# A change to a kernel

A Trainium2 kernel in raw Bass. Each change is traced through the code before it is run; then its result is given, and at the end why.

## The inputs

From the reference program:

~~~python
kernel_name = 'mk_conv_attn_hybrid_d4_conv_nhwc128_r2_65a61b'
~~~

The reference program's inputs, by name, type and shape:

~~~text
x: float32 [2, 32, 32, 64]
L0_conv_w_in: float32 [256, 64]
L0_conv_conv_w: float32 [128, 1, 3, 3]
L0_conv_conv_b: float32 [128]
L0_conv_x_proj_w: float32 [4, 40, 128]
L0_conv_dt_w: float32 [4, 128, 8]
L0_conv_dt_b: float32 [4, 128]
L0_conv_A_logs: float32 [512, 16]
L0_conv_Ds: float32 [512]
L0_conv_ln_w: float32 [128]
L0_conv_ln_b: float32 [128]
L0_conv_w_out: float32 [64, 128]
L1_conv_Wf: float32 [64, 64]
L1_conv_bf: float32 [64]
L1_conv_Wi: float32 [64, 64]
L1_conv_bi: float32 [64]
L1_conv_Wd: float32 [64, 64]
L1_conv_bd: float32 [64]
L1_conv_A_real: float32 [32, 7, 7]
L1_conv_A_imag: float32 [32, 7, 7]
L1_conv_B_real: float32 [32, 7, 7]
L1_conv_B_imag: float32 [32, 7, 7]
L2_attn_w_in: float32 [384, 64]
L2_attn_w_out: float32 [64, 128]
L2_attn_b_out: float32 [64]
L2_attn_ln_w: float32 [64]
L2_ffn_router_w: float32 [64, 8]
L2_ffn_router_b: float32 [8]
L2_ffn_expert_w: float32 [8, 64, 64]
L2_ffn_expert_b: float32 [8, 64]
L3_attn_v_matrix: float32 [4, 8, 1, 64, 64]
L3_attn_q_matrix: float32 [4, 8, 1, 64, 64]
L3_ffn_sigma: float32 [16]
L3_ffn_phi: float32 [2048, 16]
L3_ffn_M_u: float32 [4, 3, 64, 64]
L3_ffn_M_phi_plus: float32 [4, 16, 64, 64]
L3_ffn_M_phi_minus: float32 [4, 16, 64, 64]
L3_ffn_log_weights: float32 [4]
L3_ffn_gumbel: float32 [4]
~~~

## The kernel

This version passes the check below. Parts that the changes do not touch are left out, as marked.

~~~python
from contextlib import ExitStack
import numpy as np
import concourse.bass as bass
from concourse import mybir
F32 = mybir.dt.float32
F32R = mybir.dt.float32r
ALU = mybir.AluOpType
ACT = mybir.ActivationFunctionType
AX = mybir.AxisListType
ADD, SUB, MUL, MAX, MIN = ALU.add, ALU.subtract, ALU.mult, ALU.max, ALU.min
P = 128
B, H, W, C = 2, 32, 32, 64
L = H * W
HALF = L // 2
DI, NS, RANK = 128, 16, 8
DIRS = (1, 2, 3, 0)
ND = len(DIRS)
GROUPS = DI // (P // NS)
UNITS = ND * B * GROUPS
PER = B * GROUPS
C2 = C // 2
KK = 49
HEADS, DH = 4, 32
TILES = 8
UN = TILES * B
E = 8
LAYERS, LH = 4, 8
KF = 16
TAPS = 3
TOE = 2 * HALF + 1
SPANS = ((0, 64), (64, 128), (128, 256), (256, 512))
LOG_RATE_MAX, STEP_MIN = 69.0, 1e-28
_o = 0
CONST = {}
# ... lines 35 to 38 left out
NCONST = _o
V_CONVB, V_D, V_LNW, V_LNB, V_BF, V_BI, V_BD, V_BOUT, NVEC = 0, 1, 5, 6, 7, 9, 11, 13, 14
R_LNW, R_RB, R_LW, R_GU, NROW = 0, 64, 72, 76, 80
STEPS = {
# ... lines 43 to 50 left out
def wait(engine, sem, value):
    if isinstance(value, int) and value <= 0:
        return
    engine.wait_ge(sem, value)
def program(nc, x_cm, consts, vec, rows, sel_c, w_in, conv_w, w_dt, w_bc, par, w_out, w_gate, ab, dft,
            w_qv, w_k, w_attn, w_router, w_expert, b_expert, v_t, q_t, phi, sigma, m_phi, m_u, out):
    with ExitStack() as ctx:
        def sb(name, shape, dtype=F32):
            return ctx.enter_context(nc.sbuf_tensor(name, shape, dtype))
        sems = {}
        def sig(name):
            if name not in sems:
                sems[name] = ctx.enter_context(nc.semaphore(name))
            return sems[name]
        steps_made = {engine: 0 for engine in STEPS}
        def step_of(name):
            return next((engine, names.index(name) + 1) for engine, names in STEPS.items() if name in names)
        def reach(name):
            engine, value = step_of(name)
            steps_made[engine] += 1
            assert steps_made[engine] == value, name
            return sig(engine + "_steps")
        def after(name):
            engine, value = step_of(name)
            return sig(engine + "_steps"), value
        ps = ctx.enter_context(nc.psum_tensor("ps", [P, 8, HALF], F32))
        def banks(a, n=2):
            return ps[:, a:a + n, :].rearrange("p a n -> p (a n)")
# ... lines 79 to 85 left out
        def con(name):
            return cst[:, CONST[name][0]:CONST[name][1]]
# ... lines 88 to 93 left out
        AREA = 36 * L + KF
        area = sb("area", [P, AREA])
        cut = [0]
        def take(n):
            a = cut[0]
            cut[0] += n
            assert cut[0] <= AREA, cut
            return area[:, a:a + n]
        xs = take(B * 4 * L).rearrange("p (b k n) -> p b k n", b=B, k=4)
# ... lines 103 to 107 left out
        tz, ta, te, tw = take(L), take(L), take(L), take(L)
        ysum = (tz, ta)
        tu = tok[:].rearrange("p j n -> p (j n)")
        high = lambda t: t.bitcast(F32R)
# ... lines 112 to 177 left out
        phi_dram = nc.dram_tensor("phi_scaled", [2 * KF, 640], F32)
        def chainer(engine, sem):
            count = [0]
            def link(ins, hold=True):
                count[0] += 1
                ins.then_inc(sem, 1)
                if hold:
                    engine.wait_ge(sem, count[0])
            return link
        HEAD = 8
        def scan_loop(engine, slot):
            for s in range(HEAD):
                slot(0, s)
            with engine.Fori(0, ND - 1) as k:
                for s in range(HEAD, PER):
                    slot(k, s)
                for s in range(HEAD):
                    slot(k + 1, s)
            for s in range(HEAD, PER):
                slot(ND - 1, s)
        def split_slot(k, s):
            b, i = divmod(s, GROUPS)
            return B * k + b, b, i
        def following(k, b):
            return (k, 1) if b == 0 else (k + 1, 0)
        def ends(k, b):
            return isinstance(k, int) and k == ND - 1 and b == B - 1
        def image_half(u):
            b, h = divmod(u, 2)
            return b, h, slice(h * HALF, (h + 1) * HALF)
        def in_image_order(b, d, h):
            if d == 1:
                return xs[:, b, 1, ::-1][:, h * HALF:(h + 1) * HALF]
            grid = xs[:, b, d, :].rearrange("p (w h) -> p h w", w=W)
            if d == 2:
                grid = grid[:, ::-1, ::-1]
            return grid[:, 16 * h:16 * h + 16, :]
        def steps_pair(i):
            return banks((0, 6)[i % 2])
        centered_bank = (4, 5, 2, 3)
        var_bank = (0, 1, 4, 5)
        POOL_COLS = 160
        def recurrence(engine, link, cols):
            def pairs(t):
                return t.rearrange("p (r n) -> p r n", r=2)[:, :, cols]
# ... lines 223 to 225 left out
            def both(t):
                return t.unsqueeze(1).broadcast_to([P, 2, width])
            def tt(out, a, b, op, hold=True):
                link(engine.tensor_tensor(out, a, b, op), hold)
# ... lines 230 to 233 left out
            if engine is nc.vector:
                engine.wait_ge(sig("gates_out"), 1)
                for half_r in range(2):
                    ins = engine.tensor_scalar(sp_r[:, half_r * HALF:(half_r + 1) * HALF], ps[:, 4 + half_r, :],
                                               vecs[:, V_BD + half_r:V_BD + half_r + 1], 0.0, ADD, MAX)
                ins.then_inc(sig("relu_out"), 1)
            engine.wait_ge(sig("relu_out"), 1)
# ... lines 241 to 263 left out
        def units(t):
            return t.rearrange("p (u c) -> p u c", u=UN)
        def over(t, n):
            return t.unsqueeze(2).broadcast_to([P, t.shape[1], n])
        tok_flat = tok[:].rearrange("p j n -> p (j n)")
        st_sum, st_var, st_rstd, st_dif = (small[:, a:a + UN] for a in (64, 80, 96, 112))
        bn = small[:, 256:352].rearrange("p (u s) -> p u s", u=UN)
        def norm_dve(dve, link, n, src, dst):
            for u in range(UN):
                ins = dve.bn_stats(bn[:, u, :], units(src)[:, u, :])
            link(ins)
            dve.tensor_tensor(st_sum, bn[:, :, 1], bn[:, :, 4], ADD)
            link(dve.tensor_tensor(st_dif, bn[:, :, 1], bn[:, :, 4], SUB), False)
            link(dve.tensor_tensor(st_var, bn[:, :, 2], bn[:, :, 5], ADD))
            link(dve.tensor_tensor(st_dif, st_dif, st_dif, MUL))
            dve.scalar_tensor_tensor(st_var, st_dif, C / 4, st_var, MUL, ADD).then_inc(sig("norm_var"), 1)
            link(dve.scalar_tensor_tensor(units(ln_c), over(st_sum, C), -0.5, units(src), MUL, ADD))
            dve.wait_ge(sig("norm_rstd"), n)
            dve.tensor_tensor(units(dst), units(ln_c), over(st_rstd, C), MUL).then_inc(sig("normed"), 1)
        def norm_act(act, link, n):
            act.wait_ge(sig("norm_var"), n)
            link(act.activation(st_rstd, st_var, ACT.Ln, bias=eps5[:], scale=1.0 / C))
            act.activation(st_rstd, st_rstd, ACT.Exp, scale=-0.5).then_inc(sig("norm_rstd"), 1)
        def filtered(engine, k, a, s):
            wait(engine, sig("convolved"), 2 * k + s + 1)
            if s == 0 and (not isinstance(k, int) or k >= 2):
                engine.wait_ge(sig("mixed"), k - 1)
            b = 0 if engine is nc.scalar else 1
            dst, src = filt[64 * s:64 * s + 64, a, b, :], banks(2 + 2 * s)[64 * b:64 * b + 64]
            if b == 0:
                engine.activation(dst, src, ACT.Copy).then_inc(sig("filtered_0"), 1)
            else:
                engine.tensor_copy(dst, src).then_inc(sig("filtered_1"), 1)
        def filter_loop(engine, split_rows):
            def pair_of(k0, more):
                for a in range(2):
                    for s in range(2):
                        filtered(engine, k0 + a, a, s)
                    if more:
                        split_rows(k0 + 2 + a, a)
            pair_of(0, True)
            with engine.Fori(1, KF // 2 - 1) as pair:
                pair_of(2 * pair, True)
            pair_of(KF - 2, False)
        def copy_g(engine, l, copy, src):
            b = 0 if engine is nc.vector else 1
            engine.wait_ge(sig("g_done"), l + 1)
            own = slice(64 * b, 64 * b + 64)
            extra = () if b == 0 else (ACT.Copy,)
            for row in range(2):
                at = slice(64 * row, 64 * row + 64)
                copy(g_two[at, b, at], src[own, own], *extra)
            copy(g_sb[own, own], src[own, own], *extra).then_inc(sig(f"g_ready_{b}"), 1)
        def back(engine):
            engine.wait_ge(sig("mixed"), KF)
            h = 0 if engine is nc.scalar else 1
            dst = y_back[:, h * HALF:(h + 1) * HALF].rearrange("p (g n) -> p g n", n=P)[:, :, ::-1]
            src = ps[:, h, :].rearrange("p (g n) -> p g n", n=P)
            if h == 0:
                engine.activation(dst, src, ACT.Copy).then_inc(sig("back_0"), 1)
            else:
                engine.tensor_copy(dst, src).then_inc(sig("back_1"), 1)
        block = ctx.enter_context(nc.Block())
        @block.sync
        def _(sp):
            def load(name, dst, src):
                sp.dma_start(dst, src).then_inc(sig(name), 16)
# ... lines 331 to 349 left out
            def restack(n, b):
                for what, (ready, parts) in enumerate((("delta_split", (ta, te)), ("u_split", (tu, tw)))):
                    wait(sp, sig(ready), n + 1)
                    if what == 0:
                        wait(sp, sig("steps_spread"), GROUPS * (n - 1))
                    for part, src in enumerate(parts):
                        for half in range(2):
                            sp.dma_start(stack[64 * part:64 * part + 64, b, what, half, :].bitcast(F32),
                                         src[64 * half:64 * half + 64]).then_inc(sig("stacked"), 16)
# ... lines 359 to 372 left out
            load("token_weights_in", b_exp_sb, b_expert)
            sp.wait_ge(sig("m_added"), 4)
            load("ar_in", ar_in, m_u)
            sp.wait_ge(*after("attn_done"))
            sp.wait_ge(sig("phi_out"), 16)
            for odd, cols in ((0, HALF), (1, HALF + 1)):
                src = bass.AP(phi_dram, 640 * odd + 1 - odd, [[1, P], [2 * 640, KF], [1, cols]])
                sp.dma_start(toep[:, :, odd * HALF:odd * HALF + cols], src).then_inc(sig("toep_in"), 16)
            for h in range(2):
                sp.wait_ge(sig("out_ready"), h + 1)
                sp.dma_start(out[:, h * HALF:(h + 1) * HALF], fin[:, h * HALF:(h + 1) * HALF]).then_inc(sig("stored"), 16)
            sp.wait_ge(sig("stored"), 32)
        @block.gpsimd
        def _(pool):
            link = chainer(pool, sig("pool_step"))
            for pad in pads:
                pool.memset(pad.bitcast(F32), 0.0)
            pool.memset(eps8[:], 1e-8)
            pool.memset(eps5[:], 1e-5).then_inc(reach("eps_set"), 1)
            pool.wait_ge(sig("w_in_in"), 16)
            pool.wait_ge(sig("conv_w_in"), 16)
            pool.tensor_tensor(w_taps.rearrange("p (t d) -> p t d", t=9), w_in_sb[:, 0:DI].unsqueeze(1).broadcast_to([P, 9, DI]),
                               convw_b.rearrange("p (t d) -> p t d", t=9), MUL).then_inc(reach("taps_ready"), 1)
            pool.memset(sig_sb[:, 1:2], 0.25).then_inc(reach("quarter"), 1)
            pool.wait_ge(*after("quarter"))
            pool.wait_ge(sig("filters_in"), 32)
            link(pool.tensor_tensor(sig_sb[:, 2:3], sig_sb[:, 0:1], sig_sb[:, 1:2], ALU.pow))
            pool.tensor_scalar(phi_sb, phi_sb, sig_sb[:, 2:3], None, MUL).then_inc(reach("phi_scaled"), 1)
            pool.wait_ge(sig("sel_in"), 16)
            pool.tensor_copy(sel[:].rearrange("p v m -> p (v m)"), sel_in).then_inc(reach("sel_ready"), 1)
            def rest(n):
                wait(pool, sig("w_rest"), n + 1)
                pool.tensor_tensor(te, te, tw, ADD).then_inc(sig("rest_ready"), 1)
            def low(n):
                wait(pool, sig("delta_high"), n + 1)
                pool.tensor_tensor(high(te), tz, ta, SUB).then_inc(sig("delta_split"), 1)
            def slot(k, s):
                n, b, i = split_slot(k, s)
                if ends(k, b) and i >= GROUPS - 2:
                    return
                if i == 0:
                    wait(pool, sig("c_ready"), n + 1)
                wait(pool, sig("scanned"), GROUPS * n + i + 1)
                pool.tensor_tensor(state[:, i % 8, :], state[:, i % 8, :], c_rep[:, b, :],
                                   MUL).then_inc(sig("weighed"), 1)
                if i == 7 and not ends(k, b):
                    rest(n + 1)
                if i == 10 and not ends(k, b):
                    low(n + 1)
            rest(0)
            low(0)
            for dst, r, ready in ((bi2, 3, "spec_out"), (ai2, 1, "spec_ready")):
                pool.wait_ge(sig(ready), 1)
                pool.tensor_scalar(dst[:, 0, :], spec[:, r, :], -1.0, None, MUL)
                pool.tensor_copy(dst[:, 1, :], spec[:, r, :]).then_inc(sig("signed"), 1)
            scan_loop(pool, slot)
            recurrence(pool, link, slice(HALF - POOL_COLS, HALF))
            pool.sem_inc(sig("pool_recurred"), 1)
            def of_span(g):
                return w_seg.rearrange("p k (g e) -> p k g e", g=4)[:, :, g, :]
            for i in range(4):
                plus, minus = (m_in[i][:, s].rearrange("p (k e) -> p k e", k=KF) for s in range(2))
                pool.wait_ge(sig("m_weighted"), 2 * (i + 1))
                ins = pool.tensor_tensor(of_span(3 - i), plus, minus, ADD)
                if i:
                    link(ins)
                    ins = pool.tensor_tensor(of_span(3 - i), of_span(3 - i), of_span(4 - i), ADD)
                ins.then_inc(sig("m_added"), 1)
            for n, u in enumerate(range(1, UN, 2)):
                pool.wait_ge(sig("weighted"), u + 1)
                part = prods[u % 4]
                link(pool.tensor_tensor(part[:, 0:4 * C], part[:, 0:4 * C], part[:, 4 * C:8 * C], ADD))
                link(pool.tensor_tensor(part[:, 0:2 * C], part[:, 0:2 * C], part[:, 2 * C:4 * C], ADD))
                pool.tensor_tensor(units(xn)[:, u, :], part[:, 0:C], part[:, C:2 * C], ADD).then_inc(sig("odd_sum"), 1)
            for i in range(4):
                pool.wait_ge(sig("ar_weighted"), i + 1)
                new = w_ar[:, 3 - i].rearrange("p a m -> p (a m)")
                if i == 0:
                    pool.tensor_copy(new, ar_in[:, 0, :]).then_inc(sig("ar_added"), 1)
                else:
                    pool.wait_ge(sig("ar_added"), i)
                    pool.tensor_tensor(new, w_ar[:, 4 - i].rearrange("p a m -> p (a m)"), ar_in[:, i, :],
                                       ADD).then_inc(sig("ar_added"), 1)
            pool.wait_ge(*after("lin_done"))
            pool.memset(u_t[:, :, 0:1], 0.0).then_inc(sig("u_t_zero"), 1)
            def weights(k, a):
                if not isinstance(k, int) or k >= 2:
                    pool.wait_ge(sig("mixed"), k - 1)
                pool.tensor_copy(w_work[:, a:a + 1, :], w_seg[:, bass.ds(k, 1), :]).then_inc(sig("w_work_set"), 1)
            pool.wait_ge(sig("m_added"), 4)
            for a in range(2):
# ... lines 464 to 468 left out
        def _(act):
# ... lines 470 to 489 left out
            def set_weights(k):
                act.activation(w_now.unsqueeze(1), w_all[:, bass.ds(k, 1), :, :],
                               ACT.Copy).then_inc(sig("w_now_set"), 1)
                act.activation(bias_now[:].unsqueeze(1), par_sb[:, bass.ds(k, 1), 16:17],
                               ACT.Copy).then_inc(sig("bias_set"), 1)
            def set_rates(k):
                wait(act, sig("decayed"), PER * k)
                act.activation(par_now[:].unsqueeze(1), par_sb[:, bass.ds(k, 1), 0:16],
                               ACT.Copy).then_inc(sig("rates_set"), 1)
            def soft(n, k, b, step):
                src = banks(6) if isinstance(n, int) and n == 0 else banks(4)
                if step == "z":
                    wait(act, sig("projected"), 3 * n + 1)
                    wait(act, sig("stacked"), 128 * n)
                    wait(act, sig("bias_set"), k + 1)
                    act.activation(ta, src, ACT.Abs, bias=bias_now[:]).then_inc(sig("abs_ready"), 1)
                    act.activation(tz, src, ACT.Identity, bias=bias_now[:]).then_inc(sig("tz_ready"), 1)
                elif step == "exp":
                    wait(act, sig("abs_ready"), n + 1)
                    act.activation(te, ta, ACT.Exp, scale=-1.0).then_inc(sig("exp_ready"), 1)
                elif step == "one_plus":
                    wait(act, sig("exp_ready"), n + 1)
                    act.activation(tw, te, ACT.Identity, bias=1.0).then_inc(sig("w_ready"), 1)
                elif step == "log":
                    wait(act, sig("w_ready"), n + 1)
                    act.activation(ta, tw, ACT.Ln).then_inc(sig("log_ready"), 1)
                elif step == "rest":
                    wait(act, sig("log_ready"), n + 1)
                    act.activation(tw, tw, ACT.Identity, bias=1.0, scale=-1.0).then_inc(sig("w_rest"), 1)
                elif step == "b":
                    wait(act, sig("projected"), 3 * n + 2)
                    act.activation(b_rep[:, b, :], src, ACT.Copy).then_inc(sig("b_ready"), 1)
                elif step == "delta":
                    wait(act, sig("delta_ready"), n + 1)
                    act.activation(high(ta), tz, ACT.Copy).then_inc(sig("delta_high"), 1)
                elif step == "u":
                    wait(act, sig("u_ready"), n + 1)
                    act.activation(high(tu), tw, ACT.Copy).then_inc(sig("u_high"), 1)
                elif step == "c":
                    wait(act, sig("projected"), 3 * n + 3)
                    act.activation(c_rep[:, b, :], src, ACT.Copy).then_inc(sig("c_ready"), 1)
            soft_at = {5: ["z", "exp"], 6: ["b", "one_plus"], 7: ["c", "log"], 8: ["rest"], 11: ["delta"],
                       12: ["u"]}
            def slot(k, s):
# ... lines 534 to 537 left out
                act.activation(steps_pair(i), steps_pair(i), ACT.Exp,
                               scale=par_now[:, i:i + 1]).then_inc(sig("decayed"), 1)
                nk, nb = following(k, b)
                for step in soft_at.get(i, []) if not ends(k, b) else []:
                    soft(n + 1, nk, nb, step)
                if ends(k, b) and i == 7:
                    act.wait_ge(sig("y_centered"), 2)
                    wait(act, sig("stacked"), 128 * B * ND)
                    act.activation(centered, banks(4), ACT.Copy)
                    act.activation(te, banks(4), ACT.Square).then_inc(sig("y_squares"), 2)
                if i == 4:
                    pk, pb = (k - 1, 1) if b == 0 else (k, 0)
                    if not isinstance(pk, int) or 0 <= pk < ND - 1:
                        wait(act, sig("summed"), 4 * n)
                        act.activation(xs[:, pb, bass.ds(pk, 1), :], banks(4).unsqueeze(1),
                                       ACT.Copy).then_inc(sig("y_free"), 1)
                if s == 14 and not (isinstance(k, int) and k == ND - 1):
                    set_weights(k + 1)
                if s == PER - 1 and not (isinstance(k, int) and k == ND - 1):
                    set_rates(k + 1)
            act.wait_ge(sig("w_bc_in"), 16)
# ... lines 559 to 564 left out
            def conv_out(b):
                act.wait_ge(sig("conv_done"), b + 1)
                act.activation(xs[:, b, 3, :], banks(0), ACT.Silu,
                               bias=vecs[:, V_CONVB:V_CONVB + 1]).then_inc(sig("xc_ready"), 1)
            def gate_out(b):
                act.wait_ge(sig("z_done"), b + 1)
                act.activation(z_gate[:, b, :], banks(6), ACT.Silu).then_inc(sig("z_ready"), 1)
# ... lines 572 to 601 left out
            def square(u):
                b, h, cols = image_half(u)
                act.wait_ge(sig("y_centered"), u + 1)
                act.activation(squares[b][:, cols], ps[:, centered_bank[u], :], ACT.Square).then_inc(sig("y_squares"), 1)
            def root(u):
                b, h, cols = image_half(u)
                act.wait_ge(sig("y_var"), u + 1)
                link(act.activation(squares[b][:, cols], ps[:, var_bank[u], :], ACT.Ln, bias=eps5[:]))
                act.activation(squares[b][:, cols], squares[b][:, cols], ACT.Exp, scale=-0.5).then_inc(sig("y_rstd"), 1)
            def affine(u):
                b, h, cols = image_half(u)
                act.wait_ge(sig("y_normed"), u + 1)
                act.activation(ysum[b][:, cols], ysum[b][:, cols], ACT.Identity, bias=vecs[:, V_LNB:V_LNB + 1],
                               scale=vecs[:, V_LNW:V_LNW + 1]).then_inc(sig("y_affine"), 1)
# ... lines 616 to 621 left out
            def pairs(t):
                return t.rearrange("p (r n) -> p r n", r=2)
# ... lines 624 to 650 left out
            def to_tokens(n, dst, first=2):
                for h in range(2):
                    act.wait_ge(sig("turned"), 2 * n - 1 + h)
                    act.activation(dst[:, h * HALF:(h + 1) * HALF], ps[:, first + h, :],
                                   ACT.Copy).then_inc(sig("turned_out"), 1)
# ... lines 656 to 661 left out
            def v_and_q(h):
                act.wait_ge(sig("qv_done"), h + 1)
                act.activation(v_tok[:, h * L:(h + 1) * L], banks(2), ACT.Copy).then_inc(sig("v_out"), 1)
                act.wait_ge(sig("q_shifted"), h + 1)
                act.activation(q_e[:, h * L:(h + 1) * L], q_e[:, h * L:(h + 1) * L], ACT.Exp).then_inc(sig("q_exp"), 1)
# ... lines 667 to 702 left out
            def toep_high(k, a):
                if not isinstance(k, int) or k >= 2:
                    act.wait_ge(sig("convolved"), 2 * k - 2)
                act.activation(toep_hl[:, a, 0:1, :], toep[:, bass.ds(k, 1), :], ACT.Copy).then_inc(sig("toep_high"), 1)
            act.wait_ge(sig("toep_in"), 32)
            for a in range(2):
# ... lines 709 to 720 left out
        def _(dve):
            link = chainer(dve, sig("dve_step"))
            pair_ps = ps[:, 7, 0:2]
            def group_norm(x, n):
                for h in range(2):
                    link(dve.bn_stats(small[:, 8 + 6 * h:14 + 6 * h], x[:, h * HALF:(h + 1) * HALF]))
                dve.bn_aggr(small[:, 0:2], small[:, 8:20]).then_inc(sig("gn_stats"), 1)
                dve.wait_ge(sig("gn_pair"), n)
                link(dve.tensor_copy(small[:, 20:22], pair_ps))
                link(dve.tensor_tensor(small[:, 2:3], small[:, 0:1], small[:, 20:21], SUB))
                dve.scalar_tensor_tensor(small[:, 3:4], small[:, 2:3], small[:, 2:3], small[:, 21:22],
                                         MUL, ADD).then_inc(sig("gn_var"), 1)
                dve.wait_ge(sig("gn_rstd"), n)
            dve.wait_ge(sig("x_in"), 16)
            group_norm(x_res, 1)
            dve.tensor_scalar(x_norm, x_res[:], small[:, 20:21], small[:, 5:6], SUB, MUL).then_inc(sig("gn_out"), 1)
            for b in range(B):
                own, other = slice(64 * b, 64 * b + 64), slice(64 * (1 - b), 64 * (1 - b) + 64)
                dve.wait_ge(sig("x_high"), b + 1)
                dve.tensor_tensor(pads[b][other, 1:33, 1:33], x_norm[own].rearrange("p (h w) -> p h w", h=H),
                                  pads[b][own, 1:33, 1:33].bitcast(F32), SUB).then_inc(sig("x_low"), 1)
            dve.wait_ge(sig("front_high"), 1)
            dve.tensor_tensor(front_hl[:, 1, :], w_front, front_hl[:, 0, :].bitcast(F32), SUB).then_inc(sig("front_low"), 1)
            dve.wait_ge(sig("par_in"), 16)
            rates = par_sb[:, :, 0:16]
            dve.tensor_scalar(rates, rates, LOG_RATE_MAX, None, MIN).then_inc(sig("par_min"), 1)
            dve.wait_ge(sig("par_exp"), 1)
            dve.tensor_scalar(rates, rates, -1.0, None, MUL).then_inc(sig("par_neg"), 1)
            dve.wait_ge(sig("vecs_in"), 16)
            link(dve.tensor_reduce(small[:, 24:25], vecs[:, V_D:V_D + 4], AX.X, ADD))
            link(dve.tensor_scalar(small[:, 26:28], vecs[:, V_BF:V_BF + 2], 2.0, None, ADD))
            logits, peak, probs, hard = small[:, 36:40], small[:, 44:45], small[:, 40:44], small[:, 48:52]
            rank = con("rank")
            dve.wait_ge(sig("rows_in"), 16)
            dve.wait_ge(sig("consts_in"), 16)
            link(dve.tensor_tensor(logits, rowb[:, R_LW:R_LW + 4], rowb[:, R_GU:R_GU + 4], ADD))
            link(dve.tensor_reduce(peak, logits, AX.X, MAX))
            dve.tensor_scalar(small[:, 45:46], peak, -1.0, None, MUL).then_inc(reach("pick_logits"), 1)
            dve.wait_ge(*after("pick_exp"))
            link(dve.tensor_reduce(peak, probs, AX.X, ADD))
            link(dve.reciprocal(peak, peak))
            link(dve.tensor_scalar(probs, probs, peak, None, MUL))
            link(dve.tensor_reduce(peak, probs, AX.X, MAX))
            link(dve.tensor_scalar(hard, probs, peak, None, ALU.is_equal))
            link(dve.tensor_tensor(hard, hard, rank[:, 4:8], MUL))
            link(dve.tensor_reduce(peak, hard, AX.X, MAX))
            link(dve.tensor_scalar(hard, hard, peak, None, ALU.is_equal))
            link(dve.tensor_tensor(hard, hard, probs, SUB))
            link(dve.tensor_tensor(small[:, 56:60], hard, probs, ADD))
            dve.tensor_scalar(small[:, 60:64], small[:, 56:60], con("sign"), None, MUL).then_inc(reach("picked"), 1)
            def finish_soft(n, k, b, step):
                if step == 0:
                    wait(dve, sig("tz_ready"), n + 1)
                    wait(dve, sig("log_ready"), n + 1)
                    dve.scalar_tensor_tensor(tz, tz, STEP_MIN, ta, MAX, ADD).then_inc(sig("soft_sum"), 1)
                elif step == 1:
                    wait(dve, sig("soft_sum"), n + 1)
                    wait(dve, sig("rest_ready"), n + 1)
                    dve.tensor_tensor(tz, tz, te, ADD).then_inc(sig("delta_ready"), 1)
                elif step == 2:
                    wait(dve, sig("delta_ready"), n + 1)
                    dve.tensor_tensor(tw.unsqueeze(1), tz.unsqueeze(1),
                                      xs[:, b, bass.ds(k, 1), :], MUL).then_inc(sig("u_ready"), 1)
                elif step == 3:
                    wait(dve, sig("u_high"), n + 1)
                    dve.tensor_tensor(high(tw), tw, tu, SUB).then_inc(sig("u_split"), 1)
            def drive_unit(n, b, i):
                if i == 0:
                    wait(dve, sig("b_ready"), n + 1)
                wait(dve, sig("drives_spread"), GROUPS * n + i + 1)
                wait(dve, sig("scanned"), GROUPS * n + i - 3)
                dve.tensor_tensor(drive[:, i % 4, :], banks(2), b_rep[:, b, :], MUL).then_inc(sig("driven"), 1)
            def slot(k, s):
                n, b, i = split_slot(k, s)
                nk, nb = following(k, b)
                if i < GROUPS - 1:
                    drive_unit(n, b, i + 1)
                elif not ends(k, b):
                    drive_unit(n + 1, nb, 0)
                wait(dve, sig("decayed"), GROUPS * n + i + 1)
                wait(dve, sig("driven"), GROUPS * n + i + 1)
                wait(dve, sig("summed"), 4 * n + i // 4 - 1)
                dve.tensor_tensor_scan(state[:, i % 8, :], steps_pair(i), drive[:, i % 4, :], 0.0,
                                       MUL, ADD).then_inc(sig("scanned"), 1)
                if i in (8, 9, 10, 12) and not ends(k, b):
                    finish_soft(n + 1, nk, nb, {8: 0, 9: 1, 10: 2, 12: 3}[i])
                if isinstance(k, int) and k == ND - 1 and s == GROUPS + 4:
                    dve.wait_ge(sig("summed"), 4 * (B * ND - 1))
                    dve.scalar_tensor_tensor(ysum[0], xs[:, 0, 3, :], small[:, 24:25], banks(4),
                                             MUL, ADD).then_inc(sig("y_last"), 1)
            def scan_orders(b):
                dve.wait_ge(sig("xc_ready"), b + 1)
                nat = xs[:, b, 3, :]
                turned_grid = nat.rearrange("p (h w) -> p w h", h=H)
                dve.tensor_copy(xs[:, b, 0, :].rearrange("p (w h) -> p w h", w=W), turned_grid)
                dve.tensor_copy(xs[:, b, 1, :], nat[:, ::-1])
                dve.tensor_copy(xs[:, b, 2, :].rearrange("p (w h) -> p w h", w=W),
                                turned_grid[:, ::-1, ::-1]).then_inc(sig("orders_ready"), 1)
            scan_orders(0)
            dve.wait_ge(sig("orders_ready"), 1)
            for step in range(3):
                finish_soft(0, 0, 0, step)
            pair_sum = lambda t: dve.tensor_tensor(t[:, 0:HALF], t[:, 0:HALF], t[:, HALF:L], ADD)
            dve.wait_ge(sig("spec_sq"), 1)
            pair_sum(response[0]).then_inc(sig("mag_sq"), 1)
            finish_soft(0, 0, 0, 3)
            scan_orders(1)
            dve.wait_ge(sig("z_done"), 2)
            drive_unit(0, 0, 0)
            dve.wait_ge(sig("scale_logs"), 1)
            pair_sum(response[1]).then_inc(sig("scale_sum"), 1)
            dve.wait_ge(sig("scale_exp"), 1)
            for r in range(2):
                ins = dve.scalar_tensor_tensor(spec[:, r, :], response[1][:, 0:HALF], 0.95, spec[:, r, :], MUL, MUL)
            ins.then_inc(sig("spec_ready"), 1)
            scan_loop(dve, slot)
            for i in (GROUPS - 2, GROUPS - 1):
                dve.wait_ge(sig("scanned"), UNITS)
                dve.tensor_tensor(state[:, i % 8, :], state[:, i % 8, :], c_rep[:, 1, :],
                                  MUL).then_inc(sig("weighed_last"), 1)
            dve.wait_ge(sig("y_free"), B * (ND - 1) + 1)
            dve.wait_ge(sig("summed"), 4 * B * ND)
            for h in range(2):
                _, _, cols = image_half(2 + h)
                y = ysum[1][:, cols]
                grid = y.rearrange("p (h w) -> p h w", w=W)
                flipped, turned, turned_back = (in_image_order(1, d, h) for d in (1, 0, 2))
                link(dve.scalar_tensor_tensor(y, xs[:, 1, 3, cols], small[:, 24:25], ps[:, 4 + h, :], MUL, ADD))
                link(dve.tensor_tensor(y, y, flipped, ADD))
                link(dve.tensor_tensor(grid, grid, turned, ADD))
                dve.tensor_tensor(grid, grid, turned_back, ADD).then_inc(sig("y_ready"), 1)
            def normalise(u):
                b, h, cols = image_half(u)
                dve.wait_ge(sig("y_rstd"), u + 1)
                src = centered[:, cols] if b == 0 else ps[:, centered_bank[u], :]
                dve.tensor_tensor(ysum[b][:, cols], src, (te, tw)[b][:, cols],
                                  MUL).then_inc(sig("y_normed"), 1)
            def gate(u):
                b, h, cols = image_half(u)
                dve.wait_ge(sig("y_affine"), u + 1)
                dve.tensor_tensor(ysum[b][:, cols], ysum[b][:, cols], z_gate[:, b, cols], MUL).then_inc(sig("y_gated"), 1)
# ... lines 862 to 868 left out
            group_norm(x_res, 2)
            dve.tensor_scalar(xn1, x_res[:], small[:, 20:21], small[:, 5:6], SUB, MUL).then_inc(sig("gn_out"), 1)
            dve.wait_ge(sig("gates_done"), 1)
            dve.tensor_copy(sp_x, banks(6)).then_inc(sig("x_out"), 1)
# ... lines 873 to 880 left out
            dve.wait_ge(*after("k_done"))
            link(dve.tensor_reduce(small[:, 128:129], ps[:, 4:8, :].rearrange("p a n -> p (a n)"), AX.X, MAX))
            dve.tensor_scalar(small[:, 129:130], small[:, 128:129], -1.0, None, MUL).then_inc(reach("k_max"), 1)
            q_banks = banks(0).rearrange("p (u h d) -> p u h d", u=8, h=HEADS)
            def q_half(h):
                st = small[:, 136 + 32 * h:168 + 32 * h]
                rep = st.rearrange("p (u h) -> p u h", u=8).unsqueeze(3).broadcast_to([P, 8, HEADS, DH])
                return st, rep, q_e[:, h * L:(h + 1) * L].rearrange("p (u h d) -> p u h d", u=8, h=HEADS)
            for h in range(2):
                st, rep, q = q_half(h)
                dve.wait_ge(sig("qv_done"), h + 1)
                link(dve.tensor_reduce(st.rearrange("p (u h) -> p u h", u=8), q_banks, AX.X, MAX))
                dve.tensor_tensor(q, q_banks, rep, SUB).then_inc(sig("q_shifted"), 1)
            dve.wait_ge(*after("k_exp"))
            link(dve.tensor_scalar(small[:, 131:132], small[:, 130:131], float(B * L * np.sqrt(DH)), None, MUL))
# ... lines 896 to 906 left out
            def row(col, n=C):
                return rowb[:, col:col + n].unsqueeze(1).broadcast_to([P, UN, n])
            dve.wait_ge(*after("attn_out"))
            norm_dve(dve, link, 2, banks(4), xn_t)
# ... lines 911 to 916 left out
            top, top2, den = gates[:, 3 * P:3 * P + UN], gates[:, 3 * P + UN:3 * P + 2 * UN], gates[:, 4 * P:4 * P + UN]
            ranks = rank.unsqueeze(1).broadcast_to([P, UN, E])
            dve.wait_ge(*after("router_done"))
            link(dve.tensor_tensor(lg, ps[:, 2, 0:P].rearrange("p (u e) -> p u e", u=UN), row(R_RB, E), ADD))
            link(dve.tensor_reduce(top, lg, AX.X, MAX))
            dve.tensor_tensor(lg, lg, over(top, E), SUB).then_inc(reach("r_shifted"), 1)
            dve.wait_ge(*after("r_exp"))
            def first_best(dst, src, best):
                link(dve.tensor_reduce(best, src, AX.X, MAX))
                link(dve.tensor_tensor(dst, src, over(best, E), ALU.is_equal))
                link(dve.tensor_tensor(dst, dst, ranks, MUL))
                link(dve.tensor_reduce(den, dst, AX.X, MAX))
                link(dve.tensor_tensor(dst, dst, over(den, E), ALU.is_equal))
            first_best(g2, lg, top)
# ... lines 931 to 938 left out
            for u in range(UN):
                dve.wait_ge(sig("expert_done"), u + 1)
                if u >= 4 and u % 2:
                    dve.wait_ge(sig("odd_sum"), (u - 4) // 2 + 1)
                elif u >= 4:
                    dve.wait_ge(sig("even_sum"), (u - 4) // 2 + 1)
                dve.tensor_tensor(prods[u % 4].rearrange("p (e c) -> p e c", e=E),
                                  ps[:, 4 + u % 4, :].rearrange("p (e c) -> p e c", e=E),
                                  g2[:, u, :].unsqueeze(2).broadcast_to([P, E, C]), MUL).then_inc(sig("weighted"), 1)
                if u % 2 == 1:
                    dve.wait_ge(sig("weighted"), u)
# ... lines 950 to 974 left out
            def toep_low(k, a):
                dve.wait_ge(sig("toep_high"), k + 1)
                dve.tensor_tensor(toep_hl[:, a, 1:2, :], toep[:, bass.ds(k, 1), :],
                                  toep_hl[:, a, 0:1, :].bitcast(F32), SUB).then_inc(sig("toep_low"), 1)
            for a in range(2):
                toep_low(a, a)
# ... lines 981 to 984 left out
            dve.wait_ge(sig("xn_high"), 1)
            dve.tensor_tensor(xn_hl[:, 1, :], xn, xn_hl[:, 0, :].bitcast(F32), SUB).then_inc(sig("xn_low"), 1)
            filter_loop(dve, toep_low)
            back(dve)
# ... lines 989 to 993 left out
        def _(pe):
            def half(ap, h):
                return ap[:, h * HALF:(h + 1) * HALF]
            def pair_mean(n):
                pe.wait_ge(sig("gn_stats"), n)
                pe.matmul(ps[:, 7, 0:2], con("pair"), small[:, 0:2], start=True, stop=True).then_inc(sig("gn_pair"), 1)
# ... lines 1000 to 1006 left out
            def convolution(b, h):
                for t in range(9):
                    dy, dx = divmod(t, 3)
                    for part in range(2):
                        mm = pe.matmul(ps[:, h, :], front_hl[:, part, t * DI:(t + 1) * DI],
                                       pads[b][:, 16 * h + dy:16 * h + dy + 16, dx:dx + W],
                                       start=(t + part == 0), stop=(t + part == 9))
                if h == 1:
                    mm.then_inc(sig("conv_done"), 1)
            def gate(b):
                for h in range(2):
                    for part in range(2):
                        mm = pe.matmul(ps[:, 6 + h, :], front_hl[:, part, 10 * DI:11 * DI],
                                       pads[b][:, 16 * h + 1:16 * h + 17, 1:1 + W], start=(part == 0), stop=(part == 1))
                mm.then_inc(sig("z_done"), 1)
            def project(n, k, b, what, h):
                first = isinstance(n, int) and n == 0
                if h == 0:
# ... lines 1025 to 1029 left out
                    else:
                        wait(pe, sig(("tz_ready", "b_ready")[what - 1]), n + 1)
                mm = pe.matmul(ps[:, (6 if first else 4) + h, :].unsqueeze(1), w_now[:, what, :],
                               xs[:, b, bass.ds(k, 1), h * HALF:(h + 1) * HALF], start=True, stop=True)
# ... lines 1034 to 1066 left out
            def center_first(step):
                term, h = divmod(step, 2)
                if step == 0:
                    pe.wait_ge(sig("y_free"), B * (ND - 1))
                    pe.wait_ge(sig("y_last"), 1)
                src = in_image_order(0, term, h) if term < 3 else half(ysum[0], h)
                mm = pe.matmul(ps[:, centered_bank[h], :], con("center"), src, start=(term == 0), stop=(term == 3))
                if term == 3:
                    mm.then_inc(sig("y_centered"), 1)
# ... lines 1076 to 1106 left out
            mm.then_inc(sig("spec_done"), 1)
            pe.wait_ge(sig("orders_ready"), 1)
            pe.wait_ge(sig("z_ready"), 1)
            for h in range(2):
# ... lines 1111 to 1123 left out
            pe.wait_ge(*after("sel_ready"))
            pe.wait_ge(sig("orders_ready"), 2)
            scan_loop(pe, slot)
            for h in range(2):
                sum_states(B * ND - 1, 1, 3, h)
            def center(u):
                b, h, cols = image_half(u)
                pe.wait_ge(sig("y_ready"), h + 1)
                pe.matmul(ps[:, centered_bank[u], :], con("center"), ysum[b][:, cols],
                          start=True, stop=True).then_inc(sig("y_centered"), 1)
            def variance(u):
                b, h, cols = image_half(u)
                pe.wait_ge(sig("y_squares"), u + 1)
                pe.matmul(ps[:, var_bank[u], :], con("mean"), (te, tw)[b][:, cols],
                          start=True, stop=True).then_inc(sig("y_var"), 1)
            def project_out(u):
                b, h, cols = image_half(u)
                pe.wait_ge(sig("y_gated"), u + 1)
                mm = pe.matmul(ps[64 * b:64 * b + 64, h, :], w_out_sb[:], ysum[b][:, cols], start=True, stop=True)
                if b == 1:
                    mm.then_inc(sig("l0_half"), 1)
# ... lines 1145 to 1163 left out
            def turn(src, bank):
                for j in range(TILES):
                    mm = pe.transpose(ps[:, bank + j // 4, (j % 4) * P:(j % 4 + 1) * P], src(j), ident)
                    if j % 4 == 3:
                        mm.then_inc(sig("turned"), 1)
            def tile(t):
                return lambda j: t[:, j * P:(j + 1) * P]
# ... lines 1171 to 1181 left out
            def queries_and_values(h):
                for j in range(4 * h, 4 * h + 4):
                    for what in range(2):
                        mm = pe.matmul(ps[:, 2 * what + j % 4 // 2, j % 2 * 256:(j % 2 + 1) * 256], tile(xn_t)(j),
                                       w_qv_sb[:, what * 256:(what + 1) * 256], start=True, stop=True)
                mm.then_inc(sig("qv_done"), 1)
# ... lines 1188 to 1341 left out
    def part(name):
        return c[:, CONST[name][0]:CONST[name][1]]
# ... lines 1344 to 1365 left out
def layouts(i):
    two = lambda a: np.concatenate([a, a], 0)
    d = list(DIRS)
    def blocks(a):
        out = np.zeros((B, C) + a.shape[1:-1] + (B, a.shape[-1]), np.float32)
        for b in range(B):
            out[b, ..., b, :] = a
        return out.reshape((P,) + a.shape[1:-1] + (B * a.shape[-1],))
    def heads(a):
        return a.reshape(LAYERS, 4, 2, C, C).transpose(2, 4, 0, 1, 3).reshape(P, LAYERS, 4, C)
# ... lines 1376 to 1382 left out
    for col, name in ((V_BF, "bf"), (V_BI, "bi"), (V_BD, "bd")):
        vec[:, col:col + 2] = np.tile(i["L1_conv_" + name].reshape(2, C2).T, (4, 1))
    vec[:, V_BOUT] = np.tile(i["L2_attn_b_out"], 2)
# ... lines 1386 to 1426 left out
_OUT = ((P, TILES * P), "float32")
def kernel(**inputs):
    import concourse.bacc as _bacc
    from concourse.bass_utils import run_bass_kernel_spmd as _run
    arrays = {f"in_{k}_dram": np.ascontiguousarray(v) for k, v in
              layouts({k: np.asarray(v) for k, v in inputs.items()}).items()}
    nc = _bacc.Bacc("TRN2", target_bir_lowering=False, num_devices=1)
    args = [nc.dram_tensor(k, a.shape, mybir.dt.from_np(a.dtype), kind="ExternalInput").ap()
            for k, a in arrays.items()]
    out = nc.dram_tensor("out_0_dram", _OUT[0], F32, kind="ExternalOutput").ap()
    program(nc, *args, out)
    got = _run(nc, [arrays], core_ids=[0]).results[0]["out_0_dram"]
    return got[::-1].reshape(P, 4, 2, B, C).transpose(3, 1, 0, 2, 4).reshape(B, H, W, C)
~~~

## The check

Each version is built for the chip and then run in the instruction-level simulator with its race detector on. The run must end, and the outputs must be finite and agree with the reference within bounds. A version can fail by a data race, a semaphore race, a deadlock, NaN or inf, wrong values, a read of memory that it has not written, or a refusal by the build. The simulator fills memory that was never written with NaN and refuses most reads of bytes that still belong to an earlier tile. The race detector takes semaphore waits and drains, with what follows from them, as order. Queue order serves between TensorE's matmuls and transposes, except in the row-tile case below; on another engine it does not order a compute instruction's write after an earlier compute instruction's read, whatever the distance. It also counts as data races, when nothing orders them, two engines on one PSUM bank and 32-partition quadrant, reads included; two matmuls from different row tiles of one tiling mode into one bank and quadrant; and two Pool instructions in which different Q7 cores both read or both write the same 16 partitions, the cores being counted from each operand's start partition. A wait on an engine's compute instruction covers its earlier compute instructions. Most reads of SBUF or PSUM bytes last written under another tensor's name are refused, padding included.

## Change 1, to the kernel above

~~~diff
--- before.py
+++ after.py
@@ -403,6 +403,16 @@
             def rest(n):
                 wait(pool, sig("w_rest"), n + 1)
                 pool.tensor_tensor(te, te, tw, ADD).then_inc(sig("rest_ready"), 1)
+            def soft_sums(n):
+                wait(pool, sig("tz_ready"), n + 1)
+                pool.scalar_tensor_tensor(tz, tz, STEP_MIN, ta, MAX, ADD).then_inc(sig("soft_sum"), 1)
+                wait(pool, sig("soft_sum"), n + 1)
+                wait(pool, sig("rest_ready"), n + 1)
+                pool.tensor_tensor(tz, tz, te, ADD).then_inc(sig("delta_ready"), 1)
+            def times_x(n, k, b):
+                wait(pool, sig("delta_ready"), n + 1)
+                pool.tensor_tensor(tw.unsqueeze(1), tz.unsqueeze(1),
+                                   xs[:, b, bass.ds(k, 1), :], MUL).then_inc(sig("u_ready"), 1)
             def low(n):
                 wait(pool, sig("delta_high"), n + 1)
                 pool.tensor_tensor(high(te), tz, ta, SUB).then_inc(sig("delta_split"), 1)
@@ -415,11 +425,19 @@
                 wait(pool, sig("scanned"), GROUPS * n + i + 1)
                 pool.tensor_tensor(state[:, i % 8, :], state[:, i % 8, :], c_rep[:, b, :],
                                    MUL).then_inc(sig("weighed"), 1)
+                nk, nb = following(k, b)
                 if i == 7 and not ends(k, b):
                     rest(n + 1)
-                if i == 10 and not ends(k, b):
+                elif i == 8 and not ends(k, b):
+                    soft_sums(n + 1)
+                elif i == 9 and not ends(k, b):
+                    times_x(n + 1, nk, nb)
+                elif i == 10 and not ends(k, b):
                     low(n + 1)
             rest(0)
+            soft_sums(0)
+            pool.wait_ge(sig("orders_ready"), 1)
+            times_x(0, 0, 0)
             low(0)
             for dst, r, ready in ((bi2, 3, "spec_out"), (ai2, 1, "spec_ready")):
                 pool.wait_ge(sig(ready), 1)
@@ -768,22 +786,9 @@
             link(dve.tensor_tensor(hard, hard, probs, SUB))
             link(dve.tensor_tensor(small[:, 56:60], hard, probs, ADD))
             dve.tensor_scalar(small[:, 60:64], small[:, 56:60], con("sign"), None, MUL).then_inc(reach("picked"), 1)
-            def finish_soft(n, k, b, step):
-                if step == 0:
-                    wait(dve, sig("tz_ready"), n + 1)
-                    wait(dve, sig("log_ready"), n + 1)
-                    dve.scalar_tensor_tensor(tz, tz, STEP_MIN, ta, MAX, ADD).then_inc(sig("soft_sum"), 1)
-                elif step == 1:
-                    wait(dve, sig("soft_sum"), n + 1)
-                    wait(dve, sig("rest_ready"), n + 1)
-                    dve.tensor_tensor(tz, tz, te, ADD).then_inc(sig("delta_ready"), 1)
-                elif step == 2:
-                    wait(dve, sig("delta_ready"), n + 1)
-                    dve.tensor_tensor(tw.unsqueeze(1), tz.unsqueeze(1),
-                                      xs[:, b, bass.ds(k, 1), :], MUL).then_inc(sig("u_ready"), 1)
-                elif step == 3:
-                    wait(dve, sig("u_high"), n + 1)
-                    dve.tensor_tensor(high(tw), tw, tu, SUB).then_inc(sig("u_split"), 1)
+            def split_u(n):
+                wait(dve, sig("u_high"), n + 1)
+                dve.tensor_tensor(high(tw), tw, tu, SUB).then_inc(sig("u_split"), 1)
             def drive_unit(n, b, i):
                 if i == 0:
                     wait(dve, sig("b_ready"), n + 1)
@@ -802,8 +807,8 @@
                 wait(dve, sig("summed"), 4 * n + i // 4 - 1)
                 dve.tensor_tensor_scan(state[:, i % 8, :], steps_pair(i), drive[:, i % 4, :], 0.0,
                                        MUL, ADD).then_inc(sig("scanned"), 1)
-                if i in (8, 9, 10, 12) and not ends(k, b):
-                    finish_soft(n + 1, nk, nb, {8: 0, 9: 1, 10: 2, 12: 3}[i])
+                if i == 12 and not ends(k, b):
+                    split_u(n + 1)
                 if isinstance(k, int) and k == ND - 1 and s == GROUPS + 4:
                     dve.wait_ge(sig("summed"), 4 * (B * ND - 1))
                     dve.scalar_tensor_tensor(ysum[0], xs[:, 0, 3, :], small[:, 24:25], banks(4),
@@ -817,13 +822,10 @@
                 dve.tensor_copy(xs[:, b, 2, :].rearrange("p (w h) -> p w h", w=W),
                                 turned_grid[:, ::-1, ::-1]).then_inc(sig("orders_ready"), 1)
             scan_orders(0)
-            dve.wait_ge(sig("orders_ready"), 1)
-            for step in range(3):
-                finish_soft(0, 0, 0, step)
             pair_sum = lambda t: dve.tensor_tensor(t[:, 0:HALF], t[:, 0:HALF], t[:, HALF:L], ADD)
             dve.wait_ge(sig("spec_sq"), 1)
             pair_sum(response[0]).then_inc(sig("mag_sq"), 1)
-            finish_soft(0, 0, 0, 3)
+            split_u(0)
             scan_orders(1)
             dve.wait_ge(sig("z_done"), 2)
             drive_unit(0, 0, 0)
~~~

### Trace

1. The diff, hunk by hunk.
 - Pool gains `soft_sums` (tz from tz, ta, te; increments `soft_sum`, `delta_ready`) and `times_x` (tw from tz, xs; increments `u_ready`).
 - Pool `slot` adds `following`, and calls `soft_sums(n + 1)` at i = 8 and `times_x(n + 1, nk, nb)` at i = 9. The prologue gains both for n = 0, with a wait on `orders_ready` 1.
 - DVE loses `finish_soft` steps 0 to 2 and keeps step 3 as `split_u` (tw, tu, `u_split`).
 - DVE `slot` calls only `split_u` at i = 12.
 - The DVE prologue loses its `orders_ready` wait and the three steps. `split_u(0)` stays after `mag_sq`.

2. Who writes ta before the first sum? The old step 0 waited `log_ready`; `soft_sums` waits only `tz_ready`. Ahead of it on Pool, however, is `rest(n)`, with `wait(pool, sig("w_rest"), n + 1)`. ACT issues that increment in step "rest", after its own `wait(act, sig("log_ready"), n + 1)`. For n = 0, `w_rest` 1 therefore implies `log_ready` 1, so ta holds the logarithm. In the loop `rest(n + 1)` runs at i = 7 and `soft_sums(n + 1)` at i = 8: n = 1 uses `w_rest` 2, and the last, n = 7, uses `w_rest` 8. The dropped wait is implied.

3. Do the Pool instructions order each other? The first sum increments `soft_sum`, and the second waits for it and for `rest_ready`, so both tz and te have landed. `times_x` waits `delta_ready` n + 1. The Trainium skill's GPSIMD page warns that consecutive Pool instructions are no barrier between cores; each dependent pair here has a semaphore wait. These operands are full 128-partition area slices or xs, so each core also keeps its own 16 partitions.

4. Can tw be overwritten too soon? Its readers before `times_x` are ACT's "rest" and Pool's `te, te, tw`. The first is covered by `w_rest`; the second by `rest_ready`, waited on in `soft_sums`. The previous image's DMA reads of tw count in `stacked`, which ACT awaits at `128 * n` in step "z" before it goes on to write tw in "one_plus"; Pool follows ACT through `w_rest`. After `times_x`, ACT waits `u_ready` to make tu, and DVE's `split_u` waits `u_high` before writing tw. The write and both later reads are ordered.

5. Can ta, te or tz be reused too soon? ACT writes `high(ta)` only after `delta_ready`, whose instruction waited for `soft_sum`, so Pool's read of ta is over. Pool `low` rewrites te after `delta_high`, which follows `delta_ready`, so the read of te is over. ACT rewrites tz at "z" after `stacked`; that needs both splits, hence Pool's `low` and the `times_x` behind `u_ready`. For the end, `ysum` is (tz, ta): DVE writes `ysum[0]` at k = 3, s = 20, after `summed` 28 and after decayed units of n = 7. Pool's last write to tz is at n = 6, i = 8, and the stacking for n = 7 follows the whole of that chain. The last access is closed as well.

6. Does Pool see xs? For n = 0 it waits `orders_ready` 1, incremented on the last DVE copy of `scan_orders(0)`; that wait covers the first two copies. For n = 1, b = 1, k = 0, there is no wait on `orders_ready` 2. Is xs[:, 1, 0] still being written? `times_x(1, 0, 1)` comes after Pool's `scanned` wait of 16·0 + 9 + 1 = 10. DVE issues those scans after `scan_orders(1)`, and a wait on an engine's compute instruction covers its earlier compute instructions. For k = 3 the ACT copy is covered through DVE's `xc_ready` wait before `scan_orders`. ACT later overwrites a consumed direction at i = 4 of a following image, after its own earlier `u_ready` wait, so Pool's read is over.

7. Indices. PER = 32 and GROUPS = 16. At s = 9, `following` gives (k, 1); at s = 25 it gives (k + 1, 0). In the Fori, k reaches 2, so nk reaches 3. At k = 3, s = 25, `ends` is true and nothing is added; `soft_sums` last runs at k = 3, s = 8 for n = 7. HEAD = 8 places i = 8, 9 at s = 8, 9, 24, 25, all in the k part of the loop. Pool's own register forms `bass.ds(k, 1)`, and both tw and xs views are [128, 1, 1024].

8. Does the prologue stall? DVE finishes `scan_orders(0)` from ACT's `xc_ready`, and nothing in that step waits for the new Pool code. Pool then forms `u_ready` 1, ACT can form `u_high` 1, and DVE's `split_u(0)` proceeds. The `spec_sq` wait stands before it; the exact ACT prologue order is partly left out, but Pool no longer needs DVE to pass `spec_sq` before `delta_ready`, so the change loosens that dependency. `low(0)` waits ACT's `delta_high`, whose step waits for `delta_ready` 1, already made.

9. Does a middle trip stall? Pool at i = 7 waits for `w_rest`, which ACT issues in slot 8. Pool at i = 8 needs `tz_ready` from ACT slot 5. At i = 9 it needs only its own `delta_ready`. At i = 10 `low` waits ACT's slot 11, whose "delta" needs Pool's slot 8. ACT's slot 12 needs `u_ready` from Pool slot 9, and DVE's slot 12 then needs `u_high`. Every edge points back to an earlier step. PE's slot is left out, but these `weighed` increments come before the added work in their slots, and Pool's existing blocking points at i = 7 and 10 are unchanged.

10. What did DVE's removed waits order? State reuse has `wait(dve, sig("summed"), ...)`, drive has `scanned` and `driven`, and b_rep has `b_ready`. `pair_sum(response[0])` has `spec_sq`. `scan_orders(1)` follows `split_u(0)` and its `u_high`, which itself follows the moved chain. None of these rests solely on a removed wait. Each moved semaphore has one incrementing engine, Pool, and no clear.

11. Are the operations legal on Pool? All operands are fp32 SBUF, and no PSUM is touched. `tensor_tensor` MUL and ADD are already used there. `scalar_tensor_tensor` with an immediate, MAX then ADD, is new on Pool in the printed lines; the Trainium skill does not say whether the build accepts it there. MAX with 1e-28 then ADD keeps the operand order, so the arithmetic is unchanged. This remains the one unsettled point.

12. Weighing. No race, stall or value change follows from the printed lines. The riskiest new access is Pool's read of xs[:, 1, 0], closed by `wait(pool, sig("scanned"), GROUPS * n + i + 1)` behind `scan_orders(1)`. The residual risk is a build refusal of `pool.scalar_tensor_tensor`. The forecast is a pass.

Verdict before the run: it passes the check (chance of passing: 70 in 100).

### Result

The version was refused by the build.

~~~text
ValueError: I-203: Engine Pool is invalid for TensorScalarPtr instruction. Must be DVE. A scalar_tensor_tensor runs only on the Vector engine (DVE), and the compiler refuses the program. Use nc.vector.scalar_tensor_tensor
  line 1439, in kernel: program(nc, *args, out)
  line 385, in program: @block.gpsimd
  line 438, in _: soft_sums(0)
  line 408, in soft_sums: pool.scalar_tensor_tensor(tz, tz, STEP_MIN, ta, MAX, ADD).then_inc(sig("soft_sum"), 1)
~~~

## Trying a fix

Step 11 left this build question open. The build rejects Pool for I-203, a `TensorScalarPtr` instruction: line 408's `scalar_tensor_tensor` in `soft_sums`, reached from line 438's `soft_sums(0)`, runs only on DVE. Pool needs a scalar MAX, then a tensor ADD, with completion ordered between them inside `Fori` too.

~~~diff
--- before.py
+++ after.py
@@ -406,6 +406,8 @@
             def soft_sums(n):
                 wait(pool, sig("tz_ready"), n + 1)
-                pool.scalar_tensor_tensor(tz, tz, STEP_MIN, ta, MAX, ADD).then_inc(sig("soft_sum"), 1)
-                wait(pool, sig("soft_sum"), n + 1)
+                pool.tensor_scalar(tz, tz, STEP_MIN, None, MAX).then_inc(sig("soft_sum"), 1)
+                wait(pool, sig("soft_sum"), 2 * n + 1)
+                pool.tensor_tensor(tz, tz, ta, ADD).then_inc(sig("soft_sum"), 1)
+                wait(pool, sig("soft_sum"), 2 * n + 2)
                 wait(pool, sig("rest_ready"), n + 1)
                 pool.tensor_tensor(tz, tz, te, ADD).then_inc(sig("delta_ready"), 1)
~~~

Both replacement forms already appear on Pool, though not with MAX in the printed lines. Counts 2n + 1 and 2n + 2 order the in-place steps for every image, including looped ones, where `link` would keep a fixed count. Values and buffer size stay the same. The remaining risks are Pool refusing scalar MAX, a left-out wait on `soft_sum`, or a hidden ordering fault; a pass is favoured. Chance of passing: 84 in 100.

The patched version passed the check.

The run confirms that the build accepts Pool's scalar MAX and tensor ADD, and that counts 2n + 1 and 2n + 2 on `soft_sum` hold in the check; the patched version was not run on a chip. The patch cures the fault and keeps all the moved work on Pool. It gives up only the fused form: one more Pool instruction and one more wait for each of the eight values of n, that is, for each direction of each image. No other printed Pool line holds the refused instruction.

## Why change 1 failed

The deciding rule comes from the build's message: a `scalar_tensor_tensor` runs only on the Vector engine, whatever its operands, counts and waits. Before the change, the same instruction stood in `finish_soft` step 0, issued by `dve`. The build stopped at the prologue call, so it judged no later line of the failing version.

On a chip. The build refuses this version, so no program exists and nothing reaches a chip.

The trace in hindsight. The forecast in step 12 went wrong. Step 11 found the deciding instruction, saying "`scalar_tensor_tensor` with an immediate, MAX then ADD, is new on Pool in the printed lines", and left it as "the one unsettled point"; step 12 then forecast a pass, put at 70 in 100 in the verdict, with that point open. All that step 11 had for legality was that the operands were fp32 in SBUF and that other elementwise instructions already ran on Pool.

The printed code gave the warning: every `scalar_tensor_tensor` printed in the kernel before the change is issued by `dve`, while the printed Pool compute uses `tensor_tensor`, `tensor_scalar`, `tensor_copy` and `memset`. That does not prove the rule, which only the message states, but it should have turned the forecast to a refusal by the build.

Step 3's phrase that "each dependent pair here has a semaphore wait" holds, and the patched version keeps it so with a wait after each of the two instructions that replace the fused one. In step 5, the wait `summed` 28 is right: 4 · (2 · 4 − 1) = 28.

Step 8 is wrong where it says that Pool "no longer needs DVE to pass `spec_sq` before `delta_ready`": before the change, `finish_soft` steps 0 to 2, and so `delta_ready`, already stood ahead of DVE's `spec_sq` wait. What the change loosens is that DVE reaches that wait without first finishing those steps. Step 9's "Every edge points back to an earlier step" does not fit its own numbers: Pool at i = 7 waits for ACT's slot 8, and at i = 10 for ACT's slot 11. Those two waits stood there before the change. Step 4's list of the readers of tw before `times_x` leaves out ACT's "log", which reads tw to write ta; that read is covered, since ACT's "rest" waits for `log_ready` and Pool follows through `w_rest`. None of these slips decided the result.

To carry over. When a change moves an instruction to another engine, check that the instruction itself exists there, before its waits: a `scalar_tensor_tensor` stays on the Vector engine, and here Pool could take its work as a `tensor_scalar` and a plain `tensor_tensor`, between which the patch put a wait.
